# A change to a kernel

A Trainium2 kernel in raw Bass. Each change is traced through the code before it is run; then its result is given, and at the end why.

## The kernel

This version passes the check below. Parts that the changes do not touch are left out, as marked.

~~~python
import itertools
from contextlib import ExitStack
import concourse.bass as bass
from concourse import mybir
F32 = mybir.dt.float32
F32R = mybir.dt.float32r
I32 = mybir.dt.int32
U32 = mybir.dt.uint32
ALU = mybir.AluOpType
ACT = mybir.ActivationFunctionType
AX = mybir.AxisListType
P = 128
BANK = 512
BLOCK_TILES = [2, 3, 3]
NB = len(BLOCK_TILES)
FIRST_TILE = [sum(BLOCK_TILES[:b]) for b in range(NB)]
NATURAL_GROUP = 8
WINDOW = 4
LAG = 2
P_RING = 3
H_LAG = 3
H_RING = 4
W_RING = 2
WARM_UP = 10
WARM_FOLD = 4
WARM_NORM = 6
EPS = 1e-5
POST_FIRST = dict(u_copy=3, project=5, first_copy=6, project_second=7, gate=7, residual=8, stats=9, turn=13, logits=14, shift=15, compare=16, exp=17,
                  equal=18, rank=18, choose=19, weights=20, pick=21, share=23)
POST_PLACED = dict(limits=1, u_copy=2, project=3, gate=3, residual=3, stats=3, scale=4, turn=6, logits=7, shift=7, compare=8, exp=8,
                   equal=9, rank=9, choose=9, weights=10, count=11, offsets=11, slots=12, tiles=13, pick=14, share=16, gains=20)
POST_LAST = dict(u_copy=1, project=2, gate=2, residual=2, stats=4, lean=5, normalize=6, normalize_last=7, turn=8, split=9, logits=9,
                 shift=10, compare=11, exp=11, equal=12, rank=13, weights=14, pick=15, share=15, turn_r=16, copy_r=16)
POST = [POST_FIRST, POST_PLACED, POST_LAST]
TOP = 2
LOAD_GROUP = 4
POOL_SPLITS_1, POOL_SPLITS_2 = 4, 3
ROUND_1 = [4, 6, 9, 11, 12, 15, 17, 20]
SPLIT_1 = {4: 15, 5: 16, 6: 18, 7: 21}
SPLIT_2 = {3: 14, 4: 17, 5: 19, 6: 22, 7: 24}
FIRST_SLOTS = [23, 24]
POOL_LO_FROM = 14
STAGE_UNITS = 12
SECOND_ROW_UNIT = 11
TURNED_BY_VECTOR = 9
GATHER_UNIT = 19
def load_columns(nc, engine, row, last):
    return list(nc.values_load_multi_w_load_instructions(
        row, engines=[engine], min_val=0, max_val=last,
        skip_runtime_bounds_check_because="the row is a count of experts held to E - 1, times a constant")[1])
def attention_experts(nc, x, ctx, g_xattn, g_ffn, wq, bq, wk, bk, wv, bv, w1, b1, w2, b2, wr, br, out):
    _, NTOK, D = x.shape
    _, NKEY, C = ctx.shape
    HID = wq.shape[1]
    E, _, H = w1.shape
    NT = NTOK // P
    FULL = NKEY // P
    TAIL = NKEY - FULL * P
    NC = FULL + 1
    CA = C + 1
    NG = -(-NC // NATURAL_GROUP)
    NW = -(-NC // WINDOW)
    UNITS = -(-NC // 2)
    HC = H // P
    FU = E * HC
    PLACED = FIRST_TILE[-1]
    PLACED_LAST = NB - 2
    SLOT_TILES = (TOP * PLACED * P + E * (P - 1)) // P
    LOADS = -(-SLOT_TILES // LOAD_GROUP) * LOAD_GROUP
    SPAN_TILES = BLOCK_TILES[-1]
    SPAN = SPAN_TILES * P
    SCALE = float(HID) ** -0.5
    MAXN = max(BLOCK_TILES) * P
# ... lines 74 to 78 left out
    def group_chunks(g):
        return range(g * NATURAL_GROUP, min((g + 1) * NATURAL_GROUP, NC))
    def window_chunks(w):
        return range(w * WINDOW, min((w + 1) * WINDOW, NC))
    def unit_chunks(i):
        return range(2 * i, min(2 * i + 2, NC))
    NMAX = -(-NKEY // BANK)
    assert NMAX == NW and WINDOW * P == BANK and NB == 3
    STAGE_KEY = 2 * STAGE_UNITS * P
    ROUND_BLOCK = [0, 0, 1, 2]
    ROUND_KEYS = [(0, STAGE_KEY), (STAGE_KEY, NKEY), (0, NKEY), (0, NKEY)]
    ROUNDS = len(ROUND_BLOCK)
    PASS = [2 * BANK] * (ROUNDS - 1) + [BANK]
    PLACES = [-(-(last - first) // p) for (first, last), p in zip(ROUND_KEYS, PASS)]
    ROUND_AT = [0, PLACES[0], 0, 0]
    assert STAGE_KEY % PASS[0] == 0 and ROUND_AT[1] + PLACES[1] < NMAX
    SLOTS = [(r, t, key, min(PASS[r], ROUND_KEYS[r][1] - key), ROUND_AT[r] + w)
             for r in range(ROUNDS) for w, key in enumerate(range(*ROUND_KEYS[r], PASS[r])) for t in range(BLOCK_TILES[ROUND_BLOCK[r]])]
    SLOTS_UNTIL = [sum(PLACES[k] * BLOCK_TILES[ROUND_BLOCK[k]] for k in range(r + 1)) for r in range(ROUNDS)]
    MAX_UNIT = UNITS - 3
    ROW_UNIT = UNITS - 1
    FIRST_BLOCK_PASSES = [0, 1, 1, 0, 1, 1, 1, 1, 1, 1, 1, 0, 1, 1, 1, 2, 2, 2, 2, 2, 2, 2, 2, 1, 0, 0]
    assert len(FIRST_BLOCK_PASSES) == UNITS
    assert sum(FIRST_BLOCK_PASSES) == SLOTS_UNTIL[2] - SLOTS_UNTIL[0]
    assert sum(FIRST_BLOCK_PASSES[0:SECOND_ROW_UNIT - 1]) >= SLOTS_UNTIL[1] - SLOTS_UNTIL[0]
    def slots_at(b, i):
        if b == 0:
            at = SLOTS_UNTIL[0] + sum(FIRST_BLOCK_PASSES[0:i])
            return range(at, at + FIRST_BLOCK_PASSES[i])
        if b + 1 == NB or i > MAX_UNIT:
            return []
        n, places = SLOTS_UNTIL[3] - SLOTS_UNTIL[2], MAX_UNIT + 1
        return range(SLOTS_UNTIL[2] + i * n // places, SLOTS_UNTIL[2] + (i + 1) * n // places)
    def round_of(b, i):
        return b + 1 if b or i >= STAGE_UNITS else 0
    def split_unit(e):
        last_chunk = ((e + 1) * H - 1) // C
        return last_chunk // 2
    with ExitStack() as stack:
        def sb(name, shape, dt=F32):
            return stack.enter_context(nc.sbuf_tensor(name, shape, dt))
        def sem(name):
            return stack.enter_context(nc.semaphore(name))
# ... lines 122 to 134 left out
        W_SLOTS = W_RING + (NC * C) // (2 * H)
        raw_slots = raw[:, :, :].rearrange("p j c -> p (j c)")[:, 0:(W_SLOTS - W_RING) * 2 * H].rearrange(
            "p (r k n) -> p r k n", k=2, n=H)
        def weights_slot(e):
            r = e % W_SLOTS
            return w_raw[:, r, :, :] if r < W_RING else raw_slots[:, r - W_RING, :, :]
# ... lines 141 to 150 left out
        NROW = E * HC + E
# ... lines 152 to 161 left out
        norm = sb("norm", [P, NT, D])
# ... lines 163 to 203 left out
        X_SPARE, Y_RING = 3, 3
# ... lines 205 to 207 left out
        XS = ([x_spare[:, r, :] for r in range(X_SPARE)] + [norm[:, t, :] for t in range(PLACED)]
              + [xT[:, t * P:(t + 1) * P] for t in range(PLACED)])
        X_RING = len(XS)
# ... lines 211 to 219 left out
        ones = sb("ones", [P, P])
        chosen = sb("chosen", [P, TOP, PLACED, E])
        both = sb("both", [P, PLACED, E])
        offset = sb("offset", [P, PLACED + 1, E])
# ... lines 224 to 234 left out
        column_of = sb("column_of", [1, 2, LOADS], I32)
        picked_place = sb("picked_place", [P, TOP, PLACED, E])
        slot = sb("slot", [P, TOP, PLACED], U32)
        gain_of = sb("gain_of", [P, TOP, PLACED, E])
        gain = sb("gain", [P, TOP, PLACED])
        r_dram = nc.dram_tensor("routing", [E, SPAN], F32).ap()
        x_slots = nc.dram_tensor("x_slots", [SLOT_TILES * P, D], F32).ap()
        y_slots = nc.dram_tensor("y_slots", [SLOT_TILES * P, D], F32).ap()
        ps = stack.enter_context(nc.psum_tensor("ps", [P, 8, BANK], F32))
        UNIT_BANKS = [ps[:, 0:2, :], ps[:, 2:4, :]]
        MPAIR = ps[:, 4:6, :]
        UB = [ps[:, 6, :], ps[:, 7, :]]
        UPAIR = ps[:, 6:8, :]
# ... lines 248 to 260 left out
        ctx_turned, ctxT_hi_ready, ctxT_f_ready, ctxT_lo_ready = sem("ctx_turned"), sem("ctxT_hi_ready"), sem("ctxT_f_ready"), sem("ctxT_lo_ready")
        ctxT_lo_split, first_projected, first_copied, q_second_ready, drop_ready = sem("ctxT_lo_split"), sem("first_projected"), sem("first_copied"), sem("q_second_ready"), sem("drop_ready")
        ctx_hi_ready, ctx_lo_ready = sem("ctx_hi_ready"), sem("ctx_lo_ready")
        q_hi_ready = sem("q_hi_ready")
        max_scores, max_reduced, nmax_ready, max_row, row_ready = sem("max_scores"), sem("max_reduced"), sem("nmax_ready"), sem("max_row"), sem("row_ready")
        scores_ready, ex_ready, lo_ready, ex_used = sem("scores_ready"), sem("ex_ready"), sem("lo_ready"), sem("ex_used")
        pool_lo_ready = sem("pool_lo_ready")
        u_copied, projected, logits_ready, soft_in, exp_ready = sem("u_copied"), sem("projected"), sem("logits_ready"), sem("soft_in"), sem("exp_ready")
        xT_lo_ready, routed_ready, r_turned, r_copied = sem("xT_lo_ready"), sem("routed_ready"), sem("r_turned"), sem("r_copied")
        w1_hi_ready, w2_hi_ready, w_lo_ready = sem("w1_hi_ready"), sem("w2_hi_ready"), sem("w_lo_ready")
        below_ready, tables_ready, slots_zeroed, zeroes_in = sem("below_ready"), sem("tables_ready"), sem("slots_zeroed"), sem("zeroes_in")
        chosen_ready, rows_counted, columns_ready, slots_ready, gain_ready = sem("chosen_ready"), sem("rows_counted"), sem("columns_ready"), sem("slots_ready"), sem("gain_ready")
        rows_placed, bias_1_in, bias_2_in = sem("rows_placed"), sem("bias_1_in"), sem("bias_2_in")
        xs_in = [sem(f"xs_in{r}") for r in range(X_RING)]
        xs_turned, xs_hi_ready, xs_lo_ready = sem("xs_turned"), sem("xs_hi_ready"), sem("xs_lo_ready")
        hs_made, hs_summed, hs_turned, hs_hi_ready, hs_lo_ready = sem("hs_made"), sem("hs_summed"), sem("hs_turned"), sem("hs_hi_ready"), sem("hs_lo_ready")
        ys_made, ys_copied, ys_summed = sem("ys_made"), sem("ys_copied"), sem("ys_summed")
        ys_stored = [sem(f"ys_stored{r}") for r in range(Y_RING)]
        lean_ready, w1_lo_split, w2_lo_split = sem("lean_ready"), sem("w1_lo_split"), sem("w2_lo_split")
        rows_fetched, first_summed, placed_ready = sem("rows_fetched"), sem("first_summed"), sem("placed_ready")
        h_made, h_ready, h_lo_ready, h_used = sem("h_made"), sem("h_ready"), sem("h_lo_ready"), sem("h_used")
        r_stored, y_scaled, y_added = sem("r_stored"), sem("y_scaled"), sem("y_added")
        r_b_in = [sem("r_b_in0"), sem("r_b_in1")]
        sum_turned, y_turned, result_ready = sem("sum_turned"), sem("y_turned"), sem("result_ready")
        dve_step = sem("dve_step")
        def width(b):
            return BLOCK_TILES[b] * P
        def tiles(b):
            return slice(FIRST_TILE[b], FIRST_TILE[b] + BLOCK_TILES[b])
        def span(b):
            return slice(FIRST_TILE[b] * P, (FIRST_TILE[b] + BLOCK_TILES[b]) * P)
        QK_UNIT = {1: 1, 2: 8}
        TURN_X_UNIT = {2: 6}
        SPLIT_UNIT = {1: 2, 2: 9}
        ROWS_UNIT = SECOND_ROW_UNIT + 2
        def window_bank(w):
            return ps[:, [2, 3, 5, 6][w - TURNED_BY_VECTOR] if w >= TURNED_BY_VECTOR else w % 4, :]
        assert NW == TURNED_BY_VECTOR + 4
        def row_bank(r):
            return UB[1] if r == 1 else MPAIR[:, 0, :]
        def unit_scores(u, js):
            b = u // UNITS
            n = width(b)
            if b == 0:
                return ps[:, u % 2, 0:len(js) * n].rearrange("p (k n) -> p k n", n=n)
            return UNIT_BANKS[(u + 1) % 2][:, 0:len(js), 0:n]
        def max_home(s):
            if s < SLOTS_UNTIL[0]:
                return flat(UPAIR if s % 2 else MPAIR)
            if s < SLOTS_UNTIL[2]:
                return flat(MPAIR if s % 2 else UNIT_BANKS[1])
            return MPAIR[:, s % 2, :]
        assert UNITS % 2 == 0 and SLOTS_UNTIL[0] % 2 == 0 and 2 * width(0) == BANK
        POOL_LO = range(POOL_LO_FROM, UNITS)
        def wait_lo(engine, u):
            if u in POOL_LO:
                engine.wait_ge(pool_lo_ready, u - POOL_LO.start + 1)
            else:
                engine.wait_ge(lo_ready, u + 1 - (len(POOL_LO) if u >= UNITS else 0))
        def ex_whole(u, js, n):
            return shared[:, E * P + (u % P_RING) * 2 * P * BLOCK_TILES[0]:][:, 0:len(js) * n].rearrange("p (k n) -> p k n", n=n)
        def x_home(b):
            return [UB[0], ps[:, TURNED_BY_VECTOR % 4, :], UB[1]][b]
        def flat(pair):
            return pair.rearrange("p k n -> p (k n)")
        assert max(POST_FIRST.values()) < UNITS and max(POST_PLACED.values()) < UNITS and max(POST_LAST.values()) < SLOT_TILES
        LAST_TILES = slice(FIRST_TILE[-1], NT)
        END_PARTS = [range(0, SPAN_TILES - 1), range(SPAN_TILES - 1, SPAN_TILES)]
        def last_tiles(part):
            return slice(FIRST_TILE[-1] + END_PARTS[part][0], FIRST_TILE[-1] + END_PARTS[part][-1] + 1)
        def end_columns(part):
            return slice(END_PARTS[part][0] * P, (END_PARTS[part][-1] + 1) * P)
        def step_at(b, i, name):
            return POST[b].get(name) == i
        def bank_of_hidden(u):
            return ps[:, [3, 2, 1, 0][u % 4], :]
        def hs_bank(j):
            return ps[:, 2 + j % 2, :]
        def hsT_bank(j):
            return ps[:, j % 2, :]
        def ys_bank(j):
            return ps[:, 4 + j % 2, 0:2 * P]
        XS_BANK = UB[1][:, 0:P]
        NB1 = BLOCK_TILES[PLACED_LAST]
        CHOICE = ps[:, 4, :]
        bounds = list(itertools.accumulate([NB1 * E, NB1 * E * E, NB1 * E, NB1, PLACED, E, PLACED * E, TOP * PLACED, E], initial=0))
        lg_p = CHOICE[:, bounds[0]:bounds[1]].rearrange("p (t e) -> p t e", e=E)
        cmp_p = CHOICE[:, bounds[1]:bounds[2]].rearrange("p (t e f) -> p t e f", e=E, f=E)
# ... lines 349 to 356 left out
        def y_bank(e):
            return ps[:, 4 + (e + SLOT_TILES) % 2, :]
        def hsT(buf, j):
            return buf[:, :, :].rearrange("p r n -> p (r n)")[:, (j % 2) * H:(j % 2 + 1) * H]
        def ex_pair(buf, slot, chunks, n):
            return buf[:, slot, 0:len(chunks) * n].rearrange("p (k n) -> p k n", n=n)
        HID_AT = [2 * H, 2 * H + SPAN, 2 * H + 2 * SPAN, H]
        assert H_RING == 4 and SPAN <= H and 2 * H + 3 * SPAN <= P_RING * 2 * MAXN
        def hid(buf, u):
            at = HID_AT[u % H_RING]
            return buf[:, :, :].rearrange("p r n -> p (r n)")[:, at:at + SPAN]
# ... lines 368 to 370 left out
        def _(sync):
# ... lines 372 to 392 left out
            sync.dma_start(bias_2[:, :], b2.rearrange("(a e) d -> a (e d)", a=1).partition_broadcast(P).rearrange(
                "p a n -> p (a n)")).then_inc(bias_2_in, 16)
            sync.wait_ge(slots_zeroed, 1)
            sync.dma_start(x_slots.rearrange("(j p) d -> p j d", p=P),
                           x_spare[:, 0, :].unsqueeze(1).to_broadcast([P, SLOT_TILES, P])).then_inc(zeroes_in, 16)
            for e in range(E):
                if e == W_RING:
                    sync.wait_ge(ctx_lo_ready, NG)
                if e >= W_SLOTS:
                    sync.wait_ge(w_lo_ready, e - W_SLOTS + 1)
                slot, landed = weights_slot(e), w_in[e % W_SLOTS]
                sync.dma_start(slot[:, 0, :], w1[e]).then_inc(landed, 16)
                sync.dma_start(slot[:, 1, :].rearrange("p (c d) -> p c d", d=D),
                               w2[e].rearrange("(c p) d -> p c d", p=P)).then_inc(landed, 16)
            for pair in range(E // 2):
                split = W_RING + pair
# ... lines 409 to 414 left out
                for e in range(2 * pair, 2 * pair + 2):
                    row = b1[e:e + 1, :].partition_broadcast(P).rearrange("p a n -> p (a n)")
                    sync.dma_start(bias_1[:, e * H:(e + 1) * H], row).then_inc(bias_1_in, 16)
            def fetch_routing(e):
                if e == 0:
                    sync.wait_ge(r_stored, 16)
                if e >= 2:
                    sync.wait_ge(y_scaled, e - 1)
                row = r_dram[e:e + 1, :].partition_broadcast(P).rearrange("p a n -> p (a n)")
                sync.dma_start(r_b[:, e % 2, :], row).then_inc(r_b_in[e % 2], 16)
            def load_slots(j):
                if j == 0:
                    sync.wait_ge(rows_placed, 16 * TOP * PLACED)
                if j >= X_RING:
                    sync.wait_ge(xs_turned, j - X_RING + 1)
                sync.dma_start(XS[j % X_RING], x_slots[j * P:(j + 1) * P, :]).then_inc(xs_in[j % X_RING], 16)
            def store_slots(j):
                sync.wait_ge(ys_summed, j + 1)
                sync.dma_start(y_slots[j * P:(j + 1) * P, :], ys[:, j % Y_RING, 0, :]).then_inc(ys_stored[j % Y_RING], 16)
            for j in range(SLOT_TILES):
                load_slots(j)
            for j in range(SLOT_TILES):
                store_slots(j)
                if j == SLOT_TILES - 4:
                    fetch_routing(0)
                    fetch_routing(1)
            for e in range(2, E):
                fetch_routing(e)
            sync.wait_ge(placed_ready, PLACED)
            sync.dma_start(outv[:, 0:PLACED, :], result[:, 0:PLACED, :]).then_inc(out_done, 16)
            sync.wait_ge(result_ready, 1)
            sync.dma_start(outv[:, last_tiles(0), :], result[:, last_tiles(0), :]).then_inc(out_done, 16)
            sync.wait_ge(out_done, 16 * (1 + len(END_PARTS)))
        @block.gpsimd
        def _(pool):
            steps = [0]
            def step(ins):
                steps[0] += 1
                ins.then_inc(pool_step, 1)
                pool.wait_ge(pool_step, steps[0])
            step(nc.gpsimd.memset(ident[:, :], 0.0))
            nc.gpsimd.affine_select(out=ident[:, :], in_=ident[:, :], compare_op=ALU.not_equal, fill=1.0,
# ... lines 457 to 459 left out
            def inverse_deviation(k):
                which, b = k // NB, k % NB
                pool.wait_ge(var_ready, k + 1)
                nc.gpsimd.tensor_tensor(rstd[:, which, tiles(b)], veps[:, which, tiles(b)],
                                        minus_half[:, tiles(b)], ALU.pow).then_inc(rstd_ready, 1)
            def normalize(k):
                which, b = k // NB, k % NB
                pool.wait_ge(rstd_ready, k + 1)
                for t in range(FIRST_TILE[b], FIRST_TILE[b] + BLOCK_TILES[b]):
                    last = nc.gpsimd.tensor_scalar(norm[:, t, :], tok[:, t, :], mv[:, which, t, 0:1],
                                                   rstd[:, which, t:t + 1], ALU.subtract, ALU.mult)
                last.then_inc(norm_ready, 1)
            inverse_deviation(0)
            pool.wait_ge(first_norm, 1)
            last = TURNED_BY_VECTOR * BANK
            step(nc.gpsimd.memset(ctxT_hi[C:CA, last:NKEY].bitcast(F32), 1.0))
# ... lines 476 to 478 left out
            nc.gpsimd.memset(ch[0:TAIL, FULL, C:CA].bitcast(F32), 1.0).then_inc(ones_ready, 1)
            pool.wait_ge(ones_ready, 1)
            inverse_deviation(1)
            normalize(1)
            def split_ctxT(w):
                js = window_chunks(w)
                n = len(js) * P
                keys = slice(js[0] * P, js[0] * P + n)
                pool.wait_ge(ctxT_f_ready, w + 1)
                nc.gpsimd.tensor_tensor(ctxT_lo[0:C, keys], ctxT_f[w % len(ctxT_f)][0:C, 0:n],
                                        ctxT_hi[0:C, keys].bitcast(F32), ALU.subtract).then_inc(ctxT_lo_ready, 1)
            def split_ctx(g):
                js = group_chunks(g)
                hi = ch[:, js[0]:js[-1] + 1, 0:C]
                pool.wait_ge(ctx_in[g], 16 if js[-1] < FULL else 32)
                nc.gpsimd.tensor_copy(hi, raw[:, js[0]:js[-1] + 1, :]).then_inc(ctx_hi_ready, 1)
                pool.wait_ge(ctx_hi_ready, g + 1)
                nc.gpsimd.tensor_tensor(cl[:, js[0]:js[-1] + 1, :], raw[:, js[0]:js[-1] + 1, :],
                                        hi.bitcast(F32), ALU.subtract).then_inc(ctx_lo_ready, 1)
# ... lines 498 to 510 left out
            for u in POOL_LO:
                js = unit_chunks(u)
                n = width(0)
                pool.wait_ge(ex_ready, u + 1)
                pool.wait_ge(ex_used, u - P_RING + 1)
                nc.gpsimd.tensor_tensor(ex_pair(ex_lo, u % P_RING, js, n), ex_whole(u, js, n),
                                        ex_pair(ex_hi, u % P_RING, js, n).bitcast(F32), ALU.subtract).then_inc(pool_lo_ready, 1)
            pool.wait_ge(pool_lo_ready, len(POOL_LO))
            pool.wait_ge(row_ready, 2)
            nc.gpsimd.tensor_tensor(drop[C:CA, :], q_second[C:CA, :].bitcast(F32), q_hi[C:CA, span(0)].bitcast(F32),
                                    ALU.subtract).then_inc(drop_ready, 1)
            pool.wait_ge(drop_ready, 1)
            pool.wait_ge(ctx_lo_ready, NG)
            step(nc.gpsimd.memset(wv_sb[:, HID:HID + 1], 0.0))
            nc.gpsimd.memset(wv_sb[C:CA, HID:HID + 1], 1.0).then_inc(column_ready, 1)
            pool.wait_ge(column_ready, 1)
            step(nc.gpsimd.memset(earlier[:, :, :], 1.0))
            nc.gpsimd.affine_select(out=earlier[:, :, :], in_=earlier[:, :, :], compare_op=ALU.is_gt, fill=0.0,
# ... lines 529 to 540 left out
            nc.gpsimd.tensor_copy(nth[:, :], nth_i[:, :]).then_inc(tables_ready, 1)
            pool.wait_ge(ctxT_lo_ready, TURNED_BY_VECTOR)
            nc.gpsimd.memset(x_spare[:, 0, :], 0.0).then_inc(slots_zeroed, 1)
            inverse_deviation(NB)
            normalize(NB)
            inverse_deviation(NB + 1)
            def split_weights(e):
                pool.wait_ge(w1_hi_ready, e + 1)
                first = nc.gpsimd.tensor_tensor(w1_lo[:, e * H:(e + 1) * H], weights_slot(e)[:, 0, :],
                                                w1_hi[:, e * H:(e + 1) * H].bitcast(F32), ALU.subtract)
                if e >= POOL_SPLITS_2:
                    first.then_inc(w_lo_ready, 1)
                    return
                pool.wait_ge(w2_hi_ready, e + 1)
                nc.gpsimd.tensor_tensor(w2_lo[:, e, :, :].rearrange("p c d -> p (c d)"),
                                        weights_slot(e)[:, 1, :],
                                        w2_hi[:, e, :, :].rearrange("p c d -> p (c d)").bitcast(F32),
                                        ALU.subtract).then_inc(w_lo_ready, 1)
            def place_rows(t):
                for k in range(TOP):
                    nc.gpsimd.indirect_dma_start(x_slots[:, :], bass.IndirectOffsetOnAxis(ap=slot[:, k, t:t + 1], axis=0),
                                                 norm[:, t, :], None).then_inc(rows_placed, 16)
            pool.wait_ge(norm_ready, 2 * NB - 2)
            for e in range(POOL_SPLITS_1):
                split_weights(e)
            pool.wait_ge(slots_ready, 1)
            pool.wait_ge(zeroes_in, 16)
            for t in range(PLACED):
                place_rows(t)
            pool.wait_ge(columns_ready, 1)
            pool.wait_ge(bias_2_in, 16)
            def sum_slots(j):
                if j % LOAD_GROUP == 0:
                    columns[:] = load_columns(nc, mybir.EngineType.Pool, column_of[0:1, 1, j:j + LOAD_GROUP], (E - 1) * P)
                at = columns[j % LOAD_GROUP]
                pool.wait_ge(ys_copied, j + 1)
                half = ys[:, j % Y_RING, 0, :]
                step(nc.gpsimd.tensor_tensor(half, half, ys[:, j % Y_RING, 1, :], ALU.add))
                nc.gpsimd.tensor_tensor(half, half, bias_2[:, bass.ds(at, P)], ALU.add).then_inc(ys_summed, 1)
            columns = []
            for j in range(3):
                sum_slots(j)
            inverse_deviation(2 * NB - 1)
            for j in range(3, SLOT_TILES):
                sum_slots(j)
            pool.wait_ge(hs_turned, SLOT_TILES)
            for r in range(Y_RING):
                pool.wait_ge(ys_stored[r], 16 * len(range(r, SLOT_TILES, Y_RING)))
            for t in range(PLACED):
                for k in range(TOP):
                    nc.gpsimd.indirect_dma_start(fetched[:, t, k, :], None, y_slots[:, :],
                                                 bass.IndirectOffsetOnAxis(ap=slot[:, k, t:t + 1], axis=0)).then_inc(rows_fetched, 16)
            def add_output(e):
                pool.wait_ge(y_scaled, e + 1)
                if e > 1:
                    pool.wait_ge(y_added, e - 1)
                nc.gpsimd.tensor_tensor(acc, acc, y_r[:, e % 2, :], ALU.add).then_inc(y_added, 1)
            for e in range(1, E - 2):
                add_output(e)
        @block.scalar
        def _(act):
            act.dma_start(wq_sb[:, :], wq).then_inc(small_in, 16)
            act.dma_start(bq_sb[:, :], bq.rearrange("(h a) -> h a", a=1)).then_inc(small_in, 16)
            act.preload_act_table(ACT.Exp)
# ... lines 605 to 610 left out
            def copy_ctxT_hi(w):
                js = window_chunks(w)
                n = len(js) * P
                rows_ = CA if w < TURNED_BY_VECTOR else C
                act.wait_ge(ctx_turned, w + 1)
                if w == 0:
                    act.wait_ge(psum_ones, 1)
                nc.scalar.copy(ctxT_hi[0:rows_, js[0] * P:js[0] * P + n],
                               window_bank(w)[0:rows_, 0:n]).then_inc(ctxT_hi_ready, 1)
            def copy_ctxT_whole(w):
                n = len(window_chunks(w)) * P
                nc.scalar.copy(ctxT_f[w][0:C, 0:n], window_bank(w)[0:C, 0:n]).then_inc(ctxT_f_ready, 1)
            def copy_x(b):
                act.wait_ge(x_turned, b + 1)
                nc.scalar.copy(xT[:, span(b)], x_home(b)[:, 0:width(b)]).then_inc(x_copied, 1)
            def copy_qk(b):
                act.wait_ge(qk_made, b + 1)
                if b == 0:
                    act.wait_ge(fold_copied, 1)
                nc.scalar.activation(q_hi[:, span(b)], UB[1][0:CA, 0:width(b)], ACT.Identity,
                                     bias=bias_col[:, :]).then_inc(q_hi_ready, 1)
# ... lines 632 to 691 left out
            def round_first(e):
                act.wait_ge(scores_ready, (NB - 1) * UNITS + ((e + 1) * HC - 1) // 2 + 1)
                act.wait_ge(w_in[e % W_SLOTS], 32 * (e // W_SLOTS + 1))
                nc.scalar.copy(w1_hi[:, e * H:(e + 1) * H], weights_slot(e)[:, 0, :]).then_inc(w1_hi_ready, 1)
            def round_second(e):
                act.wait_ge(ex_used, (NB - 1) * UNITS + split_unit(e) + 1)
                nc.scalar.copy(w2_hi[:, e, :, :].rearrange("p c d -> p (c d)"), weights_slot(e)[:, 1, :]).then_inc(w2_hi_ready, 1)
            def round_slots(j):
                act.wait_ge(xs_turned, j + 1)
                if j >= 2:
                    act.wait_ge(hs_made, j - 1)
                nc.scalar.copy(xs_hi[:, j % 2, :], XS_BANK).then_inc(xs_hi_ready, 1)
# ... lines 704 to 731 left out
            def rectify_slots(j):
                act.wait_ge(hs_turned, j + 1)
                if j < 2:
                    act.wait_ge(ex_used, NB * UNITS - 2 + j)
                else:
                    act.wait_ge(ys_made, j - 1)
                nc.scalar.activation(hsT(ex_hi, j), hsT_bank(j)[:, 0:H], ACT.Relu).then_inc(hs_hi_ready, 1)
            def copy_slots(j):
                act.wait_ge(ys_made, j + 1)
                if j >= Y_RING:
                    act.wait_ge(ys_stored[j % Y_RING], 16 * (j // Y_RING))
                nc.scalar.copy(ys[:, j % Y_RING, :, :], ys_bank(j).rearrange("p (k n) -> p k n", k=2)).then_inc(ys_copied, 1)
            def rectify(u):
                act.wait_ge(h_made, u + 1)
                if u >= H_RING:
                    act.wait_ge(h_used, u - H_RING + 1)
                    act.wait_ge(h_lo_ready, u - H_RING + 1)
                elif u == H_RING - 1:
                    act.wait_ge(ys_made, SLOT_TILES - 1)
                src = bank_of_hidden(u)[:, 0:SPAN]
                nc.scalar.activation(hid(ex_hi, u), src, ACT.Relu, bias=cols[:, u:u + 1])
                nc.scalar.activation(src, src, ACT.Relu, bias=cols[:, u:u + 1]).then_inc(h_ready, 1)
# ... lines 754 to 766 left out
            for u in range(2, FU):
                rectify(u)
            act.wait_ge(result_ready, len(END_PARTS))
            act.dma_start(outv[:, last_tiles(1), :], result[:, last_tiles(1), :]).then_inc(out_done, 16)
        @block.vector
        def _(dve):
            steps = [0]
            def step(ins):
                steps[0] += 1
                ins.then_inc(dve_step, 1)
                dve.wait_ge(dve_step, steps[0])
            def statistics(which, b):
                for t in range(BLOCK_TILES[b]):
                    last = nc.vector.bn_stats(stats[:, which, FIRST_TILE[b] + t, :], tok[:, FIRST_TILE[b] + t, :])
                step(last)
                for t in range(BLOCK_TILES[b]):
                    last = nc.vector.bn_aggr(mv[:, which, FIRST_TILE[b] + t, :], stats[:, which, FIRST_TILE[b] + t, :])
                step(last)
                nc.vector.tensor_scalar(veps[:, which, tiles(b)], mv[:, which, tiles(b), 1], EPS, None,
                                        ALU.add).then_inc(var_ready, 1)
            def split_q(b):
                dve.wait_ge(q_hi_ready, b + 1)
                nc.vector.scalar_tensor_tensor(out=q_lo[:, span(b)], in0=UB[1][0:C, 0:width(b)],
                                               scalar=bias_col[0:C, :],
                                               in1=q_hi[0:C, span(b)].bitcast(F32), op0=ALU.add,
                                               op1=ALU.subtract).then_inc(q_lo_ready, 1)
            def reduce_max(s):
                r, t, _, w, place = SLOTS[s]
                dve.wait_ge(max_scores, s + 1)
                nc.vector.tensor_reduce(pmax[:, FIRST_TILE[ROUND_BLOCK[r]] + t, place:place + 1], max_home(s)[:, 0:w], AX.X,
                                        ALU.max).then_inc(max_reduced, 1)
            def finish_max(r):
                ts = tiles(ROUND_BLOCK[r])
                dve.wait_ge(max_reduced, SLOTS_UNTIL[r])
                nc.vector.tensor_reduce(nmax[:, ts], pmax[:, ts, ROUND_AT[r]:ROUND_AT[r] + PLACES[r] + (1 if r == 1 else 0)], AX.X, ALU.max,
                                        negate=True).then_inc(nmax_ready, 1)
            def row_max(r):
                b = ROUND_BLOCK[r]
                dve.wait_ge(max_row, r + 1)
                row = q_second[C:CA, :] if r == 1 else q_hi[C:CA, span(b)]
                ins = nc.vector.tensor_tensor(row, row_bank(r)[C:CA, 0:width(b)], q_hi[C:CA, span(b)].bitcast(F32), ALU.add)
                ins.then_inc(row_ready, 1)
            def split_window(w):
                js = window_chunks(w)
                keys = slice(js[0] * P, js[0] * P + len(js) * P)
                dve.wait_ge(ctxT_hi_ready, w + 1)
                nc.vector.tensor_tensor(ctxT_lo[0:C, keys], window_bank(w)[0:C, 0:len(js) * P], ctxT_hi[0:C, keys].bitcast(F32),
                                        ALU.subtract).then_inc(ctxT_lo_split, 1)
# ... lines 815 to 834 left out
            def post(b, i):
# ... lines 836 to 919 left out
                if step_at(b, i, "choose"):
                    placed = rank_p if b == PLACED_LAST else rank[:, ts, :]
                    nc.vector.tensor_scalar(chosen[:, 0, ts, :], placed, 0.0, None, ALU.is_equal)
                    nc.vector.tensor_scalar(chosen[:, 1, ts, :], placed, 1.0, None, ALU.is_equal)
                    nc.vector.tensor_scalar(both[:, ts, :], placed, float(TOP), None, ALU.is_lt).then_inc(chosen_ready, 1)
                if step_at(b, i, "limits"):
                    dve.wait_ge(tables_ready, 1)
# ... lines 927 to 936 left out
                if step_at(b, i, "slots"):
# ... lines 938 to 946 left out
                    step(nc.vector.tensor_reduce(slot_f, picked_place[:, :, :, :], AX.X, ALU.add))
                    nc.vector.tensor_copy(slot[:, :, :], slot_f).then_inc(slots_ready, 1)
                if step_at(b, i, "tiles"):
                    step(nc.vector.tensor_tensor(end_of, first_of[:, :], tiles_of, ALU.add))
# ... lines 951 to 956 left out
                if step_at(b, i, "gains"):
# ... lines 958 to 960 left out
                    step(nc.vector.tensor_reduce(gain[:, :, :], gain_of[:, :, :, :], AX.X, ALU.add))
                    nc.vector.tensor_scalar(gain[:, :, :], gain[:, :, :], tanh_g[:, 1:2], None, ALU.mult).then_inc(gain_ready, 1)
            def split_first(e):
                dve.wait_ge(w1_hi_ready, e + 1)
                nc.vector.tensor_tensor(w1_lo[:, e * H:(e + 1) * H], weights_slot(e)[:, 0, :],
                                        w1_hi[:, e * H:(e + 1) * H].bitcast(F32), ALU.subtract).then_inc(w1_lo_split, 1)
            def split_second(e):
                dve.wait_ge(w2_hi_ready, e + 1)
                nc.vector.tensor_tensor(w2_lo[:, e, :, :].rearrange("p c d -> p (c d)"), weights_slot(e)[:, 1, :],
                                        w2_hi[:, e, :, :].rearrange("p c d -> p (c d)").bitcast(F32),
                                        ALU.subtract).then_inc(w2_lo_split, 1)
            def split_slots(j):
                dve.wait_ge(xs_hi_ready, j + 1)
                nc.vector.tensor_tensor(xs_lo[:, j % 2, :], XS_BANK, xs_hi[:, j % 2, :].bitcast(F32),
                                        ALU.subtract).then_inc(xs_lo_ready, 1)
# ... lines 976 to 1020 left out
            def slot_columns(j):
                columns[j // LOAD_GROUP % 2] = load_columns(nc, mybir.EngineType.DVE, column_of[0:1, 0, j:j + LOAD_GROUP], (E - 1) * H)
            for v in range(SLOT_TILES + 1):
                if v < SLOT_TILES:
                    if v == 0:
# ... lines 1026 to 1028 left out
                        dve.wait_ge(w2_lo_split, E - POOL_SPLITS_2)
                        dve.wait_ge(bias_1_in, 16 * E)
                    dve.wait_ge(hs_made, v + 1)
                    if v >= 2:
                        dve.wait_ge(hs_turned, v - 1)
                    nc.vector.tensor_tensor(h_sum[:, v % 2, :], hs_bank(v)[:, 0:H],
                                            bias_1[:, bass.ds(columns[v // LOAD_GROUP % 2][v % LOAD_GROUP], H)],
                                            ALU.add).then_inc(hs_summed, 1)
                    if (v + 1) % LOAD_GROUP == 0 and v + 1 < SLOT_TILES:
# ... lines 1038 to 1046 left out
                if v < SLOT_TILES:
                    post(NB - 1, v)
            def scale_output(e, part=None):
                cut = slice(0, SPAN) if part is None else end_columns(part)
                if not part:
                    dve.wait_ge(h_used, (e + 1) * HC)
                    dve.wait_ge(r_b_in[e % 2], 16 * (e // 2 + 1))
                    if e == 0:
                        dve.wait_ge(ys_summed, SLOT_TILES)
                    if e > 2:
                        dve.wait_ge(y_added, e - 2)
                dst = y_r[:, e % 2, cut] if e else acc
                nc.vector.scalar_tensor_tensor(out=dst, in0=y_bank(e)[:, cut],
                                               scalar=cols[:, E * HC + e:E * HC + e + 1],
                                               in1=r_b[:, e % 2, cut], op0=ALU.add, op1=ALU.mult).then_inc(y_scaled, 1)
            def gather_sum(k, t):
                if k == 0 and t == 0:
                    dve.wait_ge(rows_fetched, 16 * TOP * PLACED)
                    dve.wait_ge(gain_ready, 1)
                    dve.wait_ge(rows_placed, 16 * TOP * PLACED)
                if k:
                    dve.wait_ge(first_summed, t + 1)
                summed = nc.vector.scalar_tensor_tensor(out=result[:, t, :], in0=fetched[:, t, k, :], scalar=gain[:, k, t:t + 1],
                                                        in1=result[:, t, :] if k else tok[:, t, :],
                                                        op0=ALU.mult, op1=ALU.add)
                summed.then_inc(placed_ready if k else first_summed, 1)
            for u in range(FU):
                e = u // HC
                if u == FU - 1:
                    scale_output(e - 1)
                dve.wait_ge(h_ready, u + 1)
                if u >= H_RING:
# ... lines 1079 to 1081 left out
                if u % HC == H_LAG and e > 0 and u < FU - 1:
                    scale_output(e - 1)
                if GATHER_UNIT <= u < GATHER_UNIT + TOP * PLACED:
                    gather_sum(*divmod(u - GATHER_UNIT, PLACED))
            for piece, base in enumerate((tok, result)):
                dve.wait_ge(sum_turned, piece + 1)
                src = UB[1 - piece][:, 0:SPAN].rearrange("p (t d) -> p t d", d=P)
                step(nc.vector.scalar_tensor_tensor(out=result[:, LAST_TILES, :], in0=src, scalar=tanh_g[:, 1:2],
                                                    in1=base[:, LAST_TILES, :], op0=ALU.mult, op1=ALU.add))
            for part in range(len(END_PARTS)):
                scale_output(E - 1, part)
            for part, turned in enumerate(END_PARTS):
                dve.wait_ge(y_turned, part + 1)
                src = ps[:, part, 0:len(turned) * P].rearrange("p (t d) -> p t d", d=P)
                ts = last_tiles(part)
                nc.vector.scalar_tensor_tensor(out=result[:, ts, :], in0=src, scalar=tanh_g[:, 1:2],
                                               in1=result[:, ts, :], op0=ALU.mult, op1=ALU.add).then_inc(result_ready, 1)
        @block.tensor
        def _(pe):
            pe.wait_ge(ident_ready, 1)
            def keep_warm(n, bank):
                for _ in range(n):
                    nc.tensor.transpose(bank[:, 0:P], ident[:, :], ident[:, :])
# ... lines 1105 to 1113 left out
            def turn_window(w):
                js = window_chunks(w)
                pe.wait_ge(ctx_in[js[0] // NATURAL_GROUP], 16 if js[-1] < FULL else 32)
                if 4 <= w < TURNED_BY_VECTOR:
                    pe.wait_ge(ctxT_f_ready, w - 3)
                elif w >= TURNED_BY_VECTOR + 2:
                    pe.wait_ge(max_reduced, SLOTS_UNTIL[0] - (NW - 1 - w))
                elif w >= TURNED_BY_VECTOR:
                    pe.wait_ge(ctxT_f_ready, w - 2)
                for k, j in enumerate(js):
                    last = nc.tensor.transpose(window_bank(w)[0:C, k * P:(k + 1) * P], raw[:, j, :], ident[:, :])
                last.then_inc(ctx_turned, 1)
            def turn_x(which, b, bank):
                if which == 0 and b == 0:
                    pe.wait_ge(first_norm, 1)
                else:
                    pe.wait_ge(norm_ready, which * NB + b)
                for t in range(BLOCK_TILES[b]):
                    last = nc.tensor.transpose(bank[:, t * P:(t + 1) * P], norm[:, FIRST_TILE[b] + t, :], ident[:, :])
                last.then_inc(x_turned, 1)
            def make_qk(b):
                dst = UB[1][0:CA, 0:width(b)]
                pe.wait_ge(fold_copied, 1)
                pe.wait_ge(x_copied, b + 1)
                nc.tensor.matmul(dst, mq_sb[:, :], xT[:, span(b)], start=True, stop=True).then_inc(qk_made, 1)
# ... lines 1139 to 1159 left out
            def turn_max(r):
                b = ROUND_BLOCK[r]
                pe.wait_ge(nmax_ready, r + 1)
                pe.wait_ge(max_reduced, SLOTS_UNTIL[r])
                if r == 1:
                    pe.wait_ge(q_lo_ready, NB)
                for t in range(BLOCK_TILES[b]):
                    ft = FIRST_TILE[b] + t
                    last = nc.tensor.matmul(row_bank(r)[C:CA, t * P:(t + 1) * P], nmax[:, ft:ft + 1], ident[:, :],
                                            start=True, stop=True)
                last.then_inc(max_row, 1)
# ... lines 1171 to 1302 left out
            def turn_slots(j):
                pe.wait_ge(xs_in[j % X_RING], 16 * (j // X_RING + 1))
                if j >= 1:
                    pe.wait_ge(xs_lo_ready, j)
                else:
                    pe.wait_ge(slots_ready, 1)
                nc.tensor.transpose(XS_BANK, XS[j % X_RING], ident[:, :]).then_inc(xs_turned, 1)
            columns = [[], []]
            def slot_columns(j):
                columns[j // LOAD_GROUP % 2] = load_columns(nc, mybir.EngineType.PE, column_of[0:1, 0, j:j + LOAD_GROUP], (E - 1) * H)
            def slot_hidden(j):
# ... lines 1314 to 1323 left out
                nc.tensor.matmul(dst, xs_hi[:, j % 2, :], w1_lo[:, bass.ds(at, H)], start=False, stop=False)
                nc.tensor.matmul(dst, xs_lo[:, j % 2, :], w1_hi[:, bass.ds(at, H)], start=False, stop=True).then_inc(hs_made, 1)
            def turn_slot_hidden(j):
                pe.wait_ge(hs_summed, j + 1)
                if j < 2:
                    wait_lo(pe, NB * UNITS - 1)
                else:
                    pe.wait_ge(hs_lo_ready, j - 1)
                for c in range(HC):
                    last = nc.tensor.transpose(hsT_bank(j)[:, c * P:(c + 1) * P], h_sum[:, j % 2, c * P:(c + 1) * P], ident[:, :])
                last.then_inc(hs_turned, 1)
# ... lines 1335 to 1348 left out
            def slot_tile(v):
                if v < SLOT_TILES:
                    slot_hidden(v)
                if v + 2 < SLOT_TILES:
                    turn_slots(v + 2)
                if 1 <= v <= SLOT_TILES:
                    turn_slot_hidden(v - 1)
                if (v + 1) % LOAD_GROUP == 0 and v + 1 < SLOT_TILES:
                    slot_columns(v + 1)
# ... lines 1358 to 1410 left out
            def turn_sum(experts, bank):
                pe.wait_ge(y_added, experts - 1)
                for t in range(SPAN_TILES):
                    last = nc.tensor.transpose(bank[:, t * P:(t + 1) * P], acc[:, t * P:(t + 1) * P], ident[:, :])
                last.then_inc(sum_turned, 1)
            def turn_expert(e, tiles_, bank, done):
                for t in tiles_:
                    at = (t - tiles_[0]) * P
                    last = nc.tensor.transpose(bank[:, at:at + P], y_r[:, e % 2, t * P:(t + 1) * P], ident[:, :])
                last.then_inc(done, 1)
# ... lines 1421 to 1442 left out
_INS = ['x', 'ctx_768', 'g_xattn', 'g_ffn', 'L0_xattn_Wq', 'L0_xattn_bq', 'L0_xattn_Wk', 'L0_xattn_bk',
        'L0_xattn_Wv', 'L0_xattn_bv', 'L0_ffn_W1', 'L0_ffn_b1', 'L0_ffn_W2', 'L0_ffn_b2', 'L0_ffn_Wr',
        'L0_ffn_br']
_OUTS = [((1, 1024, 128), 'float32')]
def kernel(**inputs):
# ... lines 1448 to 1453 left out
    for name in _INS:
        a = _np.ascontiguousarray(inputs[name])
        arrays[f"in_{name}_dram"] = a
        args.append(nc.dram_tensor(f"in_{name}_dram", a.shape, _mybir.dt.from_np(a.dtype), kind="ExternalInput").ap())
    for i, (shape, dtype) in enumerate(_OUTS):
        dt = _mybir.dt.from_np(_np.dtype(dtype))
        args.append(nc.dram_tensor(f"out_{i}_dram", shape, dt, kind="ExternalOutput").ap())
# ... lines 1461 to 1465 left out
~~~

## The check

Each version is built for the chip and then run in the instruction-level simulator with its race detector on. The run must end, and the outputs must be finite and agree with the reference within bounds. A version can fail by a data race, a semaphore race, a deadlock, NaN or inf, wrong values, a read of memory that it has not written, or a refusal by the build. The simulator fills memory that was never written with NaN and refuses most reads of bytes that still belong to an earlier tile. The race detector takes semaphore waits and drains, with what follows from them, as order. Queue order serves between TensorE's matmuls and transposes, except in the row-tile case below; on another engine it does not order a compute instruction's write after an earlier compute instruction's read, whatever the distance. It also counts as data races, when nothing orders them, two engines on one PSUM bank and 32-partition quadrant, reads included; two matmuls from different row tiles of one tiling mode into one bank and quadrant; and two Pool instructions in which different Q7 cores both read or both write the same 16 partitions, the cores being counted from each operand's start partition. A wait on an engine's compute instruction covers its earlier compute instructions. Most reads of SBUF or PSUM bytes last written under another tensor's name are refused, padding included.

## Change 1, to the kernel above

~~~diff
--- before.py
+++ after.py
@@ -43,7 +43,8 @@
 STAGE_UNITS = 12
 SECOND_ROW_UNIT = 11
 TURNED_BY_VECTOR = 9
-GATHER_UNIT = 19
+GATHER_UNIT = 22
+PLACES_UNDER_WAY, FETCHES_UNDER_WAY = 3, 2
 def load_columns(nc, engine, row, last):
     return list(nc.values_load_multi_w_load_instructions(
         row, engines=[engine], min_val=0, max_val=last,
@@ -558,6 +559,9 @@
                                         ALU.subtract).then_inc(w_lo_ready, 1)
             def place_rows(t):
                 for k in range(TOP):
+                    under_way = t * TOP + k
+                    if under_way >= PLACES_UNDER_WAY:
+                        pool.wait_ge(rows_placed, 16 * (under_way - PLACES_UNDER_WAY + 1))
                     nc.gpsimd.indirect_dma_start(x_slots[:, :], bass.IndirectOffsetOnAxis(ap=slot[:, k, t:t + 1], axis=0),
                                                  norm[:, t, :], None).then_inc(rows_placed, 16)
             pool.wait_ge(norm_ready, 2 * NB - 2)
@@ -588,6 +592,9 @@
                 pool.wait_ge(ys_stored[r], 16 * len(range(r, SLOT_TILES, Y_RING)))
             for t in range(PLACED):
                 for k in range(TOP):
+                    under_way = t * TOP + k
+                    if under_way >= FETCHES_UNDER_WAY:
+                        pool.wait_ge(rows_fetched, 16 * (under_way - FETCHES_UNDER_WAY + 1))
                     nc.gpsimd.indirect_dma_start(fetched[:, t, k, :], None, y_slots[:, :],
                                                  bass.IndirectOffsetOnAxis(ap=slot[:, k, t:t + 1], axis=0)).then_inc(rows_fetched, 16)
             def add_output(e):
~~~

### Trace

1. The diff by hunk.
- Hunk 1: `GATHER_UNIT` goes from 19 to 22, which moves `gather_sum` on the Vector queue (`fetched`, `gain`, `tok`, `result`; `rows_fetched`, `first_summed`, `placed_ready`). It also adds the constants 3 and 2.
- Hunk 2: `place_rows` gains Pool waits on `rows_placed` between scatters of `norm` into `x_slots`.
- Hunk 3: the fetch loop gains Pool waits on `rows_fetched` between gathers from `y_slots` into `fetched`.

2. Sizes. `BLOCK_TILES = [2, 3, 3]` gives PLACED = 5, TOP = 2 and ten DMAs per loop. `SPLIT_1` has keys up to 7, so E = 8, and SLOT_TILES = (1280 + 1016)//128 = 17. `SPAN <= H` with SPAN = 384 and `hs_bank(v)[:, 0:H]` within 512 columns leave H = 384 or 512. `u % HC == H_LAG` with H_LAG = 3 needs HC of at least 4, so H = 512, HC = 4 and FU = 32.

3. Does the moved gather still run ten times? The condition is `22 <= u < 32`, and u reaches 31. At u = 22, divmod(0, 5) gives (0, 0). At u = 26 it is (0, 4), at u = 27 it is (1, 0), and at u = 31 it is (1, 4). `first_summed` reaches 5 before the k = 1 pass, and `placed_ready` reaches 5 at u = 31, which meets `sync.wait_ge(placed_ready, PLACED)`. The range fits exactly, with no trip spare.

4. Does the later gather disturb `result` or `tok`? It writes `result[:, t, :]` for t in 0..4. The final pieces write `LAST_TILES`, tiles 5..7, so they are disjoint. The k = 1 read of `result` waits on `first_summed` t + 1. The first gather waits for `rows_fetched` 160, `gain_ready` and `rows_placed` 160, all full totals. Data order there is complete.

5. Can the new Pool waits deadlock? In `place_rows`, under_way 3 waits for 16, under_way 6 for 64 and under_way 9 for 112, with 48, 96 and 144 already issued. In the fetch loop, under_way 2 waits for 16 and under_way 9 for 128, with 32 and 144 issued. Every target is below what earlier DMAs supply. Those DMAs wait for nothing later on Pool.

6. Do the delayed adds on Pool close a cycle? `scale_output(3)` at u = 19 waits for `y_added` 1, which `add_output(1)` supplies after the fetches. The fetches need `hs_turned` 17 and the complete `ys_stored` counts, none of which comes from u = 19 or later. No cycle appears. The operands of the indirect DMAs are unchanged.

7. What exactly can meet the new wait in `place_rows`? At under_way 3, `pool.wait_ge(rows_placed, 16)` stands after three scatters, each with `.then_inc(rows_placed, 16)`, and no wait separates those three. Each posts its increments from 16 engines that finish independently. The Trainium skill's DMA page says nothing orders DMAs across the engines, and that two DMAs in flight on one semaphore can fill each other's counts. So 16 can be scatter 0 complete, or, for example, six parts of scatter 0, five of scatter 1 and five of scatter 2. Different increments can meet the wait.

8. Do later trips restore an identity? At under_way 4 the wait is 32 with four scatters issued (64), and none is known complete. At under_way 9 it is 112 with nine issued (144). The gap stays at 32, so each wait is a partial count over several open DMAs. Nothing makes all the increments of one pending scatter land before the first of the next.

9. Is the same true of the fetches? At under_way 2, two gathers are open (32) and the wait is for 16. At under_way 9, 144 are issued and the wait is for 128. One extra DMA is always open, so `rows_fetched` has the same ambiguity.

10. Do the printed lines hold an equivalent wait elsewhere? `xs_in` has one semaphore per ring slot, as do `ys_stored` and `r_b_in`, each with one DMA open per semaphore. `bias_1_in` at 16 * E, `rows_placed` at 160 and `out_done` wait for the total issued. Those counts name definite DMAs; the new ones do not.

11. Could the ambiguity be harmless? The intermediate waits only throttle issue. Data consumers still wait for 160, so values should stay right and no data race follows. The check nevertheless treats a wait that different increments can meet as a failure in itself.

12. Weighing. The gather range, the data order and progress all close. The fault met first is expected at the fourth scatter, `rows_placed` at 16 with three DMAs open, with the fetch waits as the second. The remaining doubt is whether the detector treats DMAs of one Pool queue as finishing in order. The forecast is a semaphore race.

Verdict before the run: it fails with a semaphore race (chance of passing: 23 in 100).

### Result

The version failed with a semaphore race.

~~~text
SemaphoreRace: Pool (I-365) waits for semaphore $183 rows_placed >= 16, which can be met by Pool (I-356) (incremented it to 16) and also by Pool (I-362) (incremented it to 48): on hardware the wait may pass after either.
~~~

## Trying a fix

Step 7 found it: Pool (I-365) waits for rows_placed ($183) >= 16, met by I-356 at 16 or I-362 at 48, with scatters 0 to 2 open. Step 9's rows_fetched waits share the slip. Each DMA under way needs its own slot semaphore; final waits must cover every slot.

~~~diff
--- before.py
+++ after.py
@@ -272,5 +272,6 @@
         below_ready, tables_ready, slots_zeroed, zeroes_in = sem("below_ready"), sem("tables_ready"), sem("slots_zeroed"), sem("zeroes_in")
         chosen_ready, rows_counted, columns_ready, slots_ready, gain_ready = sem("chosen_ready"), sem("rows_counted"), sem("columns_ready"), sem("slots_ready"), sem("gain_ready")
-        rows_placed, bias_1_in, bias_2_in = sem("rows_placed"), sem("bias_1_in"), sem("bias_2_in")
+        rows_placed = [sem(f"rows_placed{r}") for r in range(PLACES_UNDER_WAY)]
+        bias_1_in, bias_2_in = sem("bias_1_in"), sem("bias_2_in")
         xs_in = [sem(f"xs_in{r}") for r in range(X_RING)]
         xs_turned, xs_hi_ready, xs_lo_ready = sem("xs_turned"), sem("xs_hi_ready"), sem("xs_lo_ready")
@@ -279,5 +280,6 @@
         ys_stored = [sem(f"ys_stored{r}") for r in range(Y_RING)]
         lean_ready, w1_lo_split, w2_lo_split = sem("lean_ready"), sem("w1_lo_split"), sem("w2_lo_split")
-        rows_fetched, first_summed, placed_ready = sem("rows_fetched"), sem("first_summed"), sem("placed_ready")
+        rows_fetched = [sem(f"rows_fetched{r}") for r in range(FETCHES_UNDER_WAY)]
+        first_summed, placed_ready = sem("first_summed"), sem("placed_ready")
         h_made, h_ready, h_lo_ready, h_used = sem("h_made"), sem("h_ready"), sem("h_lo_ready"), sem("h_used")
         r_stored, y_scaled, y_added = sem("r_stored"), sem("y_scaled"), sem("y_added")
@@ -426,5 +428,6 @@
             def load_slots(j):
                 if j == 0:
-                    sync.wait_ge(rows_placed, 16 * TOP * PLACED)
+                    for r in range(PLACES_UNDER_WAY):
+                        sync.wait_ge(rows_placed[r], 16 * len(range(r, TOP * PLACED, PLACES_UNDER_WAY)))
                 if j >= X_RING:
                     sync.wait_ge(xs_turned, j - X_RING + 1)
@@ -562,7 +565,7 @@
                     under_way = t * TOP + k
                     if under_way >= PLACES_UNDER_WAY:
-                        pool.wait_ge(rows_placed, 16 * (under_way - PLACES_UNDER_WAY + 1))
+                        pool.wait_ge(rows_placed[under_way % PLACES_UNDER_WAY], 16 * (under_way // PLACES_UNDER_WAY))
                     nc.gpsimd.indirect_dma_start(x_slots[:, :], bass.IndirectOffsetOnAxis(ap=slot[:, k, t:t + 1], axis=0),
-                                                 norm[:, t, :], None).then_inc(rows_placed, 16)
+                                                 norm[:, t, :], None).then_inc(rows_placed[under_way % PLACES_UNDER_WAY], 16)
             pool.wait_ge(norm_ready, 2 * NB - 2)
             for e in range(POOL_SPLITS_1):
@@ -595,7 +598,8 @@
                     under_way = t * TOP + k
                     if under_way >= FETCHES_UNDER_WAY:
-                        pool.wait_ge(rows_fetched, 16 * (under_way - FETCHES_UNDER_WAY + 1))
+                        pool.wait_ge(rows_fetched[under_way % FETCHES_UNDER_WAY], 16 * (under_way // FETCHES_UNDER_WAY))
                     nc.gpsimd.indirect_dma_start(fetched[:, t, k, :], None, y_slots[:, :],
-                                                 bass.IndirectOffsetOnAxis(ap=slot[:, k, t:t + 1], axis=0)).then_inc(rows_fetched, 16)
+                                                 bass.IndirectOffsetOnAxis(ap=slot[:, k, t:t + 1], axis=0)).then_inc(
+                                                     rows_fetched[under_way % FETCHES_UNDER_WAY], 16)
             def add_output(e):
                 pool.wait_ge(y_scaled, e + 1)
@@ -1069,7 +1073,9 @@
             def gather_sum(k, t):
                 if k == 0 and t == 0:
-                    dve.wait_ge(rows_fetched, 16 * TOP * PLACED)
+                    for r in range(FETCHES_UNDER_WAY):
+                        dve.wait_ge(rows_fetched[r], 16 * len(range(r, TOP * PLACED, FETCHES_UNDER_WAY)))
                     dve.wait_ge(gain_ready, 1)
-                    dve.wait_ge(rows_placed, 16 * TOP * PLACED)
+                    for r in range(PLACES_UNDER_WAY):
+                        dve.wait_ge(rows_placed[r], 16 * len(range(r, TOP * PLACED, PLACES_UNDER_WAY)))
                 if k:
                     dve.wait_ge(first_summed, t + 1)
~~~

Each slot semaphore has one DMA open, because its next DMA is issued after the wait on its previous one. The final placement counts are 64, 48 and 48, and the fetch counts are 80 and 80, so all ten DMAs of each loop are covered. Three more semaphores should fit. A left-out use of either old name, or a hidden fault around the later gather, is the remaining risk; both look unlikely. Chance of passing: 90 in 100.

The patched version passed the check.

The run confirms that the check accepts one semaphore per slot, 3 for the scatters and 2 for the fetches; it was not run on a chip. The patch cures the fault and keeps the limits and the later gather. It gives up no part of the change, though each issue after the first 3 or 2 now waits for the particular DMA 3 or 2 places earlier. The two loops were patched together, so neither was tested alone.

## Why change 1 failed

The deciding rule is the Trainium skill's, from its DMA page: a partial count on a semaphore shared by DMAs in flight names none of them. Before the change these lines were protected because every wait on either semaphore asked for `16 * TOP * PLACED` = 160, the whole total, which only all ten DMAs together can supply.

On a chip the wait really could pass before scatter 0 had landed. No printed data consumer relies on it: `load_slots` and `gather_sum` waited for 160. Only the throttle would be looser, so likely only the checker objects (not run). The Trainium skill's hang page does warn of too many descriptors on the Pool queue, but no printed line shows a limit near.

The trace in hindsight. Steps 7 and 8 decided it, and they hold. The first result settles step 12's doubt for this wait: the checker does not take the increments of the open scatters on `rows_placed` as landing in order, though they share the Pool queue. Step 2 inferred E and H from printed constants, since their shapes are not printed. The shared `rows_fetched` of step 9 was not reached by the message, so no run shows it as a failure; the patched version does not have it. The pass bears out steps 3 to 6 on the moved gather and on progress. Step 11's claim of unharmed data was not run with the shared semaphores past the race.

To carry over. When a change adds a wait for part of a semaphore's total, whether to limit DMAs under way or to guard data, count how many DMAs incrementing that semaphore may be open at the wait. Above one, unless the wait covers all issued or the uncounted ones are issued only after a wait on the counted ones, the count names no particular DMA.
